# A change to a kernel

A Trainium2 kernel in Tile. Each change is traced through the code before it is run; then its result is given, and at the end why.

## The inputs

From the reference program:

~~~python
kernel_name = 'mk_macaron_d1_jaxref_r8_60bd49'
~~~

The reference program's inputs, by name, type and shape:

~~~text
L0_attn_x: float32 [8, 1024, 128]
L0_attn_Wk: float32 [128, 128]
L0_attn_Wq: float32 [128, 128]
L0_attn_Wv: float32 [128, 128]
L0_ffn_wqkv: float32 [2, 128, 1536]
L0_ffn_q_scale: float32 [2, 64]
L0_ffn_k_scale: float32 [2, 64]
L0_ffn_wo: float32 [2, 512, 128]
L0_ffn_ln_g: float32 [2, 128]
L0_ffn_ln_b: float32 [2, 128]
L0_ffn_w1: float32 [2, 128, 682]
L0_ffn_b1: float32 [2, 682]
L0_ffn_w2: float32 [2, 341, 128]
L0_ffn_b2: float32 [2, 128]
~~~

## The kernel

This version passes the check below. Parts that the changes do not touch are left out, as marked.

~~~python
import math
from contextlib import ExitStack
import numpy as np
import concourse.bass as bass
import concourse.tile as tile
from concourse import mybir
from concourse.masks import make_identity
F32 = mybir.dt.float32
F32R = mybir.dt.float32r
BF16 = mybir.dt.bfloat16
AF = mybir.ActivationFunctionType
ALU = mybir.AluOpType
AX = mybir.AxisListType
PSUM = bass.MemoryType.PSUM
DRAM = bass.MemoryType.DRAM
P = 128
N = 1024
CH = 256
NCH = N // CH
HEADS = 8
EPS = 1e-5
MASKED = -1e25
LN_SHIFT = 20
def run_mixed(*unit_lists):
    keyed = []
    for o, units in enumerate(unit_lists):
        for i, u in enumerate(units):
            keyed.append(((i + 0.5) / len(units), o, i, u))
    for _, _, _, u in sorted(keyed, key=lambda e: e[:3]):
        u()
class Kernel:
    def __init__(self, tc, a):
        self.tc, self.nc, self.a = tc, tc.nc, a
        self.NB = a["x"].shape[0]
    def mm3(self, out, w, x, start, stop):
        (wh, wl), (xh, xl) = w, x
# ... lines 37 to 50 stand in the diff
    def split(self, src, hi, lo, eng=None):
        self.nc.scalar.copy(hi, src)
        (eng or self.nc.gpsimd).tensor_tensor(lo, src, hi.bitcast(F32), ALU.subtract)
    def run(self):
        tc, nc, a = self.tc, self.nc, self.a
        with ExitStack() as ctx:
            c = ctx.enter_context(tc.tile_pool(name="consts", bufs=1))
            self.dram = ctx.enter_context(tc.tile_pool(name="dram", bufs=1, space=DRAM))
            self.ident = c.tile([P, P], F32, name="ident")
            make_identity(nc, self.ident)
            self.identb = c.tile([P, P], BF16, name="identb")
# ... lines 62 to 73 stand in the diff
            for i in range(2):
                m = c.tile([P, 4, P], BF16, name=f"mask{i}")
                nc.vector.tensor_copy(m, mf[:, i].unsqueeze(1).to_broadcast([P, 4, P]))
                self.masks.append(m)
            cmf = c.tile([P, P], F32, name="cmf")
# ... lines 79 to 85 stand in the diff
            self.ym = [self.dram.tile([P, N], F32, name=f"ym_{b}") for b in range(B)]
# ... lines 87 to 96 stand in the diff
            self.ffn(xin, self.x1, prelude=True)
            self.exp_tables()
            self.causal()
            self.ffn(self.x2, xout, prelude=False)
    def exp_tables(self):
        self.tc.keep_in_program_order(self.nc.scalar.preload_act_table_set("natural_log_exp_and_others"))
    def ln_rows(self, xt, n, pool, name):
        nc = self.nc
        st = pool.tile([P, n, 6], F32, tag="ln_st", name=f"{name}_st")
        mv = pool.tile([P, n, 2], F32, tag="ln_mv", name=f"{name}_mv")
        v = pool.tile([P, n], F32, tag="ln_v", name=f"{name}_v")
        z = pool.tile([P, n, P], F32, tag="ln_z", bufs=1, name=f"{name}_z")
        for i in range(n):
            nc.vector.bn_stats(st[:, i], xt[:, i])
        for i in range(n):
            nc.vector.bn_aggr(mv[:, i], st[:, i])
        nc.vector.tensor_scalar(v, mv[:, :, 1], EPS, None, ALU.add)
        r = self.rsqrt(pool, v, n, 0, name)
        for i in range(n):
            nc.vector.tensor_scalar(z[:, i], xt[:, i], mv[:, i, 0:1], r[:, i : i + 1], ALU.subtract, ALU.mult)
        return z
    def rows_to_y0(self, z, b, j, pool, ps, name):
        nc = self.nc
        p = ps.tile([P, 512], F32, tag="c", name=f"{name}_p")
        for i in range(4):
            nc.tensor.transpose(p[:, i * P : (i + 1) * P], z[:, i], self.ident)
        s = pool.tile([P, 512], F32, tag="yn", name=f"{name}_s")
        nc.scalar.copy(s, p)
        y, o = self.y[0][b], 512 * j
        nc.sync.dma_start(y[0:64, o : o + 512], s[0:64])
# ... lines 127 to 133 stand in the diff
            fl = lo.rearrange("p a b -> p (a b)") if len(shape) == 3 else lo
            for o in range(0, cols, 512):
# ... lines 136 to 148 stand in the diff
        elif part == "B":
# ... lines 150 to 168 stand in the diff
        ctx = ExitStack()
        sb = lambda name, bufs=1: ctx.enter_context(tc.tile_pool(name=name, bufs=bufs))
        wp = sb("fw")
        pa = self.pa = sb("fa", 2)
        pb = sb("fb", 2)
        pc = sb("fc", 2)
# ... lines 175 to 187 stand in the diff
                if (b, c) == (0, 0):
# ... lines 189 to 198 stand in the diff
                s["qH"] = pa.tile([P, 4, CH], F32, tag="qH", name=f"qH_{tag}")
                s["kH"] = pa.tile([P, 4, CH + 64], F32, tag="kH", name=f"kH_{tag}")
            def proj(X, half):
                def f():
                    wh, wl = s["w"]["wqk"]
                    p = ps.tile([P, 2, CH], F32, tag="a", bufs=3, name=f"p{X}{half}_{tag}")
                    for si in range(2):
                        i = 4 * X + 2 * half + si
                        self.mm3(p[:, si], (wh[:, i], wl[:, i]), (s["hh"], s["hl"]), True, True)
                    s[f"p{X}{half}"] = p
                return f
# ... lines 210 to 270 stand in the diff
                    wh, wl = s["w"]["wv"]
                    if bi == 0:
                        s["V"] = pa.tile([P, 2, 8, 65], F32, tag="V", bufs=3, name=f"V_{tag}")
                        s["Vs"] = pa.tile([P, 2, 8, 65], F32, tag="Vs", bufs=3, name=f"Vs_{tag}")
                        nc.gpsimd.memset(s["V"][:, :, :, 64:65], 1.0)
                    V, Vs = s["V"], s["Vs"]
                    p = ps.tile([P, 512], F32, tag="a", bufs=3, name=f"pv{bi}_{tag}")
                    t = slice(bi * P, (bi + 1) * P)
                    hh, hl = s["hh"][:, t], s["hl"][:, t]
                    nc.tensor.matmul(p, hh, wh, start=True, stop=False)
                    nc.tensor.matmul(p, hh, wl, start=False, stop=False)
# ... lines 282 to 305 stand in the diff
                return [rot(0), norm(0), vproj(0), vproj(1)]
            return [kfin]
        def u1_units(n):
            ci, bi = divmod(n, 2)
            l, b, c = chunks[ci]
            s = st[ci]
            tag = f"{l}_{b}_{c}_{bi}"
            d = s[f"b{bi}"] = {}
            def scores(hg):
                def f():
                    if hg == 0:
                        d["mx"] = pb.tile([P, 8], F32, tag="mx", name=f"mx_{tag}")
                    sp = ps.tile([P, 4, P], F32, tag="s", bufs=2, name=f"s{hg}_{tag}")
                    m = self.masks[1 if (c == 0 and bi == 0) else 0]
                    nc.tensor.matmul(sp.rearrange("p a b -> p (a b)"), self.identb, m.rearrange("p a b -> p (a b)"), start=True, stop=False)
                    for j in range(4):
                        g, par = j, hg
                        r = slice(64 * par, 64 * par + 64)
                        for w in range(2):
                            o = (2 * bi + w) * 64
                            nc.tensor.matmul(sp[64 * w : 64 * w + 64, j], s["qH"][r, g, o : o + 64], s["kH"][r, g, o : o + P],
                                             start=False, stop=(j == 3))
                    nc.vector.tensor_reduce(d["mx"][:, 4 * hg : 4 * hg + 4], sp, AX.X, ALU.max)
                    d[f"s{hg}"] = sp
                return f
            def exps(hg):
                def f():
                    sp = d.pop(f"s{hg}")
                    rq = s["rq"][:, :, bi * 8 + 4 * hg : bi * 8 + 4 * hg + 4]
                    nb = pb.tile([P, 4], F32, tag="nb", name=f"nb{hg}_{tag}")
                    nc.vector.tensor_tensor(nb, d["mx"][:, 4 * hg : 4 * hg + 4], rq[:, 1], ALU.mult)
                    pr = pb.tile([P, 4, P], F32, tag="P", bufs=4, name=f"P{hg}_{tag}")
                    for j in range(4):
                        nc.scalar.activation(pr[:, j], sp[:, j], AF.Exp, scale=rq[:, 0, j : j + 1], bias=nb[:, j : j + 1])
                    d[f"P{hg}"] = pr
                return f
            return [scores(0), exps(0), scores(1), exps(1)]
        def u2_units(n):
            ci, bi = divmod(n, 2)
            l, b, c = chunks[ci]
            s = st[ci]
            tag = f"{l}_{b}_{c}_{bi}"
            d = s[f"b{bi}"]
            def tr(hg):
                def f():
                    pr = d.pop(f"P{hg}")
                    pt = ps.tile([P, 4, P], F32, tag="t", bufs=2, name=f"pt{hg}_{tag}")
                    for j in range(4):
                        nc.tensor.transpose(pt[:, j], pr[:, j], self.ident)
                    t = pb.tile([P, 4, P], F32, tag="PT", bufs=3, name=f"PT{hg}_{tag}")
                    nc.scalar.copy(t, pt)
                    d[f"PT{hg}"] = t
                return f
            def pv(hg):
                def f():
                    o = ps.tile([P, 4, 65], F32, tag="t", bufs=2, name=f"O{hg}_{tag}")
                    if hg == 0:
# ... lines 363 to 370 stand in the diff
                    rc = pb.tile([P, 4], F32, tag="rc", name=f"rc{hg}_{tag}")
                    nc.vector.reciprocal(rc, o[:, :, 64])
                    nc.vector.tensor_tensor(d["on"][:, 4 * hg : 4 * hg + 4], o[:, :, 0:64], rc.unsqueeze(2).to_broadcast([P, 4, 64]), ALU.mult)
                return f
            return [tr(0), pv(0), tr(1), pv(1)]
        def u3_units(n):
            ci, bi = divmod(n, 2)
            l, b, c = chunks[ci]
            s = st[ci]
            tag = f"{l}_{b}_{c}_{bi}"
            d = s[f"b{bi}"]
            def f():
                if bi == 0:
                    s["OTh"] = pb.tile([P, 4, CH], F32R, tag="OTh", name=f"OTh_{tag}")
                    s["OTl"] = pb.tile([P, 4, CH], F32R, tag="OTl", name=f"OTl_{tag}")
                on = d.pop("on").rearrange("p a b -> p (a b)")
                pt = ps.tile([P, 4, P], F32, tag="t", bufs=2, name=f"ot_{tag}")
                for i in range(4):
                    nc.tensor.transpose(pt[:, i], on[:, i * P : (i + 1) * P], self.ident)
                h, lo = s["OTh"][:, :, bi * P : (bi + 1) * P], s["OTl"][:, :, bi * P : (bi + 1) * P]
                nc.scalar.copy(h, pt)
                nc.vector.tensor_tensor(lo, pt, h.bitcast(F32), ALU.subtract)
            return [f]
        def c0_units(ci):
            l, b, c = chunks[ci]
            s = st[ci]
            j, o = c // 2, (c % 2) * CH
            def f():
                if "wo" not in s["w"]:
# ... lines 400 to 411 stand in the diff
                for i in range(4):
# ... lines 413 to 418 stand in the diff
            return [f]
        def c_units(l, b, j):
            d = {}
# ... lines 422 to 440 stand in the diff
                nc.tensor.transpose(p, d.pop("r"), self.ident)
                rt = pc.tile([4, P], F32, tag="lrt", name=f"lrt_{tag}")
                nc.vector.tensor_copy(rt, p)
                rd = dr.tile([1, 4 * P], F32, tag="lrd", name=f"lrd_{tag}")
                nc.sync.dma_start(rd.rearrange("a (b c) -> (a b) c", b=4), rt)
# ... lines 446 to 458 stand in the diff
                self.ffn_weights(w, l, "C", wp, ps)
            vec = w["vec"]
            d = {}
# ... lines 462 to 473 stand in the diff
                p = ps.tile([P, 512], F32, tag="a", bufs=3, name=f"w1_{i}_{tag}")
                self.mm3(p, (wh[:, i], wl[:, i]), (d["zh"], d["zl"]), True, True)
                return p
# ... lines 477 to 483 stand in the diff
                def f():
# ... lines 485 to 492 stand in the diff
                    wh, wl = w["w2"]
                    self.mm3(d["p"], (wh[:, m], wl[:, m]), (uh, ul), m == 0, m == 2)
                return f
            def down():
                p = d.pop("p")
                yn = pc.tile([P, 512], F32, tag="yn", name=f"yn_{tag}")
                nc.vector.scalar_tensor_tensor(yn, p, vec[:, 1:2], d["ym"], ALU.add, ALU.add)
# ... lines 500 to 503 left out
                else:
                    xt = pc.tile([P, 4, P], F32, tag="xt", bufs=1, name=f"xt_{tag}")
                    nc.sync.dma_start(xt, xin[b][512 * j : 512 * j + 512, :].rearrange("(i p) d -> p i d", p=P))
                    pt = ps.tile([P, 4, P], F32, tag="t", bufs=2, name=f"yt_{tag}")
                    for i in range(4):
                        nc.tensor.transpose(pt[:, i], yn[:, i * P : (i + 1) * P], self.ident)
                    nc.vector.scalar_tensor_tensor(xt, pt, 0.5, xt, ALU.mult, ALU.add)
                    nc.sync.dma_start(xout[b][512 * j : 512 * j + 512, :].rearrange("(i p) d -> p i d", p=P), xt)
            return [zl, gate, up(0), up(1), up(2), down]
        def pre_units(b, j):
            def f():
                xt = pc.tile([P, 4, P], F32, tag="xt", bufs=1, name=f"px_{b}_{j}")
                nc.sync.dma_start(xt, xin[b][512 * j : 512 * j + 512, :].rearrange("(i p) d -> p i d", p=P))
                z = self.ln_rows(xt, 4, pc, f"pz_{b}_{j}")
                self.rows_to_y0(z, b, j, pc, ps, f"py_{b}_{j}")
            return [f]
# ... lines 520 to 536 stand in the diff
                    units.append(u1_units(2 * c0 + t - 5))
                if 0 <= t - 6 < nl:
                    units.append(u2_units(2 * c0 + t - 6))
                if 0 <= t - 7 < nl:
                    units.append(u3_units(2 * c0 + t - 7))
                if t >= 9 and (t - 9) % 2 == 0 and (t - 9) // 2 < cpl:
# ... lines 543 to 553 stand in the diff
    def causal(self):
        tc, nc, a, B = self.tc, self.nc, self.a, self.NB
        ctx = ExitStack()
        wp = ctx.enter_context(tc.tile_pool(name="cw", bufs=1))
        pa = ctx.enter_context(tc.tile_pool(name="ca", bufs=2))
        ps = ctx.enter_context(tc.tile_pool(name="cps", bufs=2, space=PSUM))
        W = {}
        for nm in ("Wq", "Wk"):
            st = wp.tile([P, P], F32, name=f"st{nm}")
            nc.sync.dma_start(st, a[nm])
            hi = wp.tile([P, P], F32R, name=f"{nm}h")
            lo = wp.tile([P, P], F32R, name=f"{nm}l")
            self.split(st, hi, lo)
            W[nm] = (hi, lo)
        wv = wp.tile([P, P], F32, name="wv")
        nc.sync.dma_start(wv, a["Wv"])
        isd = 1.0 / math.sqrt(P)
        st = [dict() for _ in range(B)]
        def prep(b):
            s = st[b]
            def ln():
                s["x"] = pa.tile([P, 8, P], F32, tag="x", name=f"cx_{b}")
                nc.sync.dma_start(s["x"], self.x1[b].rearrange("(i p) d -> p i d", p=P))
                s["z"] = self.ln_rows(s["x"], 8, pa, f"cz_{b}")
                for nm in ("zT",):
                    s[nm] = pa.tile([P, N], F32, tag=nm, name=f"{nm}_{b}")
                for nm in ("zh", "zl"):
                    s[nm] = pa.tile([P, N], F32R, tag=nm, bufs=1, name=f"c{nm}_{b}")
                for nm in ("qh", "ql", "kh", "kl"):
                    s[nm] = pa.tile([P, N], F32R, tag=nm, name=f"c{nm}_{b}")
                s["V"] = pa.tile([P, 8, P], F32, tag="V", name=f"cV_{b}")
            def tz(i):
                def f():
                    p = ps.tile([P, 512], F32, tag="c", name=f"cp{i}_{b}")
                    for k in range(4):
                        nc.tensor.transpose(p[:, k * P : (k + 1) * P], s["z"][:, 4 * i + k], self.ident)
                    o = slice(512 * i, 512 * i + 512)
                    nc.scalar.copy(s["zT"][:, o], p)
                    self.split(s["zT"][:, o], s["zh"][:, o], s["zl"][:, o])
                return f
            def qk(nm, h, lo, i):
# ... lines 595 to 610 left out
        def blocks(b):
            s = st[b]
            units = []
            s["x2"] = None
            def score(i):
                def f():
# ... lines 617 to 627 left out
                    pr = pa.tile([P, N], F32, tag="P", name=f"cP{i}_{b}")
# ... lines 629 to 632 left out
            def out(i):
                def f():
                    pr, sm = s.pop(f"P{i}")
                    pt = pa.tile([P, 8, P], F32, tag="PT", name=f"cPT{i}_{b}")
                    for o in range(0, i + 1, 4):
                        m = min(4, i + 1 - o)
                        p = ps.tile([P, 4, P], F32, tag="c", name=f"ct{i}{o}_{b}")
                        for k in range(m):
                            nc.tensor.transpose(p[:, k], pr[:, (o + k) * P : (o + k + 1) * P], self.ident)
                        nc.vector.tensor_copy(pt[:, o : o + m], p[:, :m])
                    po = ps.tile([P, P], F32, tag="c", name=f"co{i}_{b}")
                    for k in range(i + 1):
                        nc.tensor.matmul(po, pt[:, k], s["V"][:, k], start=k == 0, stop=k == i)
                    rc = pa.tile([P, 1], F32, tag="rc", name=f"crc{i}_{b}")
                    nc.vector.reciprocal(rc, sm)
                    nc.vector.scalar_tensor_tensor(s["x"][:, i], po, rc, s["x"][:, i], ALU.mult, ALU.add)
                return f
            def fin():
                nc.sync.dma_start(self.x2[b].rearrange("(i p) d -> p i d", p=P), s["x"])
                z = self.ln_rows(s["x"], 8, pa, f"cy_{b}")
                for j in range(2):
                    self.rows_to_y0(z[:, 4 * j : 4 * j + 4], b, j, pa, ps, f"cyy{j}_{b}")
            for i in range(8):
                units.append(score(i))
                if i:
                    units.append(out(i - 1))
            return units + [out(7), fin]
        run_mixed(prep(0))
        for b in range(B):
            run_mixed(blocks(b), prep(b + 1) if b + 1 < B else [])
# ... lines 663 to 665 left out
def constants():
    half = np.arange(0, 64, 2, dtype=np.float32)
    inv = (np.float32(1.0) / np.power(np.float32(10000.0), half / np.float32(64))).astype(np.float32)
    t = np.arange(N, dtype=np.float32)
    fr = (t[:, None] * inv[None, :]).astype(np.float32)
    base = ((half + np.float32(0.4 * 64)) / np.float32(1.4 * 64)).astype(np.float32)
    power = ((t - N // 2) / np.float32(32)).astype(np.float32)
# ... lines 673 to 682 stand in the diff
    lm[:, 0] = np.tile(m, (2, 1))
    lm[:, 1] = lm[:, 0]
# ... lines 685 to 697 stand in the diff
    b1_ = np.zeros((L, 2, 384), np.float32)
    b1_[:, :, :hid] = b1.reshape(L, 2, hid)
# ... lines 700 to 714 stand in the diff
    import concourse.bacc as bacc
    from concourse.bass_utils import run_bass_kernel_spmd
    g = {k.replace("L0_attn_", "").replace("L0_ffn_", ""): np.asarray(v) for k, v in inputs.items()}
    arrays = layout(**g)
    arrays.update(constants())
    nc = bacc.Bacc("TRN2", target_bir_lowering=False, num_devices=1)
    aps, feed = {}, {}
    for name, v in arrays.items():
        feed[f"in_{name}_dram"] = v
        aps[name] = nc.dram_tensor(f"in_{name}_dram", v.shape, mybir.dt.from_np(v.dtype), kind="ExternalInput").ap()
    aps["out"] = nc.dram_tensor("out_0_dram", arrays["x"].shape, F32, kind="ExternalOutput").ap()
# ... lines 726 to 729 left out
~~~

## The check

Each version is built for the chip and then run in the instruction-level simulator with its race detector on. The run must end, and the outputs must be finite and agree with the reference within bounds. A version can fail by a data race, a semaphore race, a deadlock, NaN or inf, wrong values, a read of memory that it has not written, or a refusal by the build. The simulator fills memory that was never written with NaN and refuses most reads of bytes that still belong to an earlier tile. Tile gives a tile its slot at its first write; tiles of one tag take their slots in the order in which the code first writes them, while other ready work may be reordered; a deadlock over slots is found when the kernel is built.

## Change 1, to the kernel above

~~~diff
--- before.py
+++ after.py
@@ -37,14 +37,14 @@
         self.nc.tensor.matmul(out, wh, xh, start=start, stop=False)
         self.nc.tensor.matmul(out, wh, xl, start=False, stop=False)
         self.nc.tensor.matmul(out, wl, xh, start=False, stop=stop)
-    def rsqrt(self, pool, v, n, shift, name):
+    def rsqrt(self, pool, v, n, shift, name, sq=None):
         nc = self.nc
-        t = pool.tile([P, n], F32, tag="rs_t", name=f"{name}_t")
-        y = pool.tile([P, n], F32, tag="rs_y", name=f"{name}_y")
-        r = pool.tile([P, n], F32, tag="rs_r", name=f"{name}_r")
+        t = pool.tile([P, n], F32, tag=f"rs_t{n}", name=f"{name}_t")
+        y = pool.tile([P, n], F32, tag=f"rs_y{n}", name=f"{name}_y")
+        r = pool.tile([P, n], F32, tag=f"rs_r{n}", name=f"{name}_r")
         nc.scalar.activation(t, v, AF.Ln, scale=float(2.0**shift))
         nc.scalar.activation(y, t, AF.Exp, scale=-0.5, bias=self.half_shift[:, 0:1] if shift else 0.0)
-        nc.vector.tensor_tensor(t, y, y, ALU.mult)
+        (sq or nc.vector).tensor_tensor(t, y, y, ALU.mult)
         nc.vector.scalar_tensor_tensor(t, t, -0.5, v, ALU.mult, ALU.mult)
         nc.vector.scalar_tensor_tensor(r, t, 1.5, y, ALU.add, ALU.mult)
         return r
@@ -62,12 +62,12 @@
             nc.vector.tensor_copy(self.identb, self.ident)
             self.center = c.tile([P, P], F32, name="center")
             nc.vector.tensor_scalar(self.center, self.ident, -1.0 / P, None, ALU.add)
-            self.ones = c.tile([P, 2], F32, name="ones")
-            nc.vector.memset(self.ones, 1.0 / P)
             self.half_shift = c.tile([P, 1], F32, name="half_shift")
             nc.vector.memset(self.half_shift, 0.5 * LN_SHIFT * math.log(2.0))
-            self.sel = c.tile([P, 4], F32, name="sel")
+            self.sel = c.tile([P, 8], F32, name="sel")
             nc.sync.dma_start(self.sel, a["sel"])
+            self.blocks = c.tile([P, P], F32, name="blocks")
+            nc.sync.dma_start(self.blocks, a["blocks"])
             self.masks = []
             mf = c.tile([P, 2, P], F32, name="mf")
             nc.sync.dma_start(mf, a["lmask"])
@@ -79,7 +79,7 @@
             nc.sync.dma_start(cmf, a["cmask"])
             self.cmask = c.tile([P, P], BF16, name="cmask")
             nc.vector.tensor_copy(self.cmask, cmf)
-            zero = c.tile([P, 1], F32, name="zero")
+            zero = c.tile([P, 4, 64], F32, name="zero")
             nc.vector.memset(zero, 0.0)
             B = self.NB
             self.y = [[self.dram.tile([P, N + 1], F32, name=f"y{k}_{b}") for b in range(B)] for k in range(2)]
@@ -87,10 +87,13 @@
             self.z = [self.dram.tile([P, N], F32, name=f"z_{b}") for b in range(B)]
             self.x1 = [self.dram.tile([N, P], F32, name=f"x1_{b}") for b in range(B)]
             self.x2 = [self.dram.tile([N, P], F32, name=f"x2_{b}") for b in range(B)]
-            for k in range(2):
-                for b in range(B):
-                    nc.sync.dma_start(self.y[k][b][64:P, 0:1], zero[64:P, :])
-                    nc.sync.dma_start(self.y[k][b][0:64, N : N + 1], zero[0:64, :])
+            self.kd = [self.dram.tile([P, 4, 64 + N], F32, name=f"kd_{b}") for b in range(B)]
+            self.vt = [self.dram.tile([64, 8, 65], F32, name=f"vt_{b}") for b in range(B)]
+            for b in range(B):
+                for k in range(2):
+                    nc.sync.dma_start(self.y[k][b][64:P, 0:1], zero[64:P, 0, 0:1])
+                    nc.sync.dma_start(self.y[k][b][0:64, N : N + 1], zero[0:64, 0, 0:1])
+                nc.sync.dma_start(self.kd[b][:, :, 0:64], zero)
             xin = [a["x"][b] for b in range(B)]
             xout = [a["out"][b] for b in range(B)]
             self.exp_tables()
@@ -127,7 +130,7 @@
         nc.sync.dma_start(y[64:P, o + 1 : o + 513], s[64:P])
     def ffn_weights(self, w, l, part, wp, ps):
         nc, a = self.nc, self.a
-        def load(name, src, cols, shape, scale=None):
+        def load(name, src, cols, shape):
             hi = wp.tile(shape, F32R, tag=name + "h", name=f"{name}h{l}")
             lo = wp.tile(shape, F32R, tag=name + "l", name=f"{name}l{l}")
             fh = hi.rearrange("p a b -> p (a b)") if len(shape) == 3 else hi
@@ -136,13 +139,11 @@
                 n = min(512, cols - o)
                 st = self.pa.tile([P, 512], F32, tag="pr", bufs=6, name=f"st_{name}{l}_{o}")
                 nc.sync.dma_start(st[:, :n], src[:, o : o + n])
-                if scale is not None:
-                    nc.vector.tensor_scalar(st[:, :n], st[:, :n], scale, None, ALU.mult)
                 self.split(st[:, :n], fh[:, o : o + n], fl[:, o : o + n], nc.vector)
             w[name] = (hi, lo)
         if part == "A":
-            vec = wp.tile([P, 4], F32, tag="vecA", name=f"vecA{l}")
-            nc.sync.dma_start(vec, a["vec"][l][:, 0:4])
+            vec = wp.tile([P, 8], F32, tag="vecA", name=f"vecA{l}")
+            nc.sync.dma_start(vec, a["vec"][l][:, 0:8])
             w["vecA"] = vec
             load("wqk", a["wqk"][l], 1024, [P, 8, P])
             load("wv", a["wv"][l], 512, [P, 512])
@@ -150,19 +151,26 @@
             load("wo", a["wo"][l], 512, [P, 4, P])
         else:
             vec = wp.tile([P, 10], F32, tag="vec", name=f"vec{l}")
-            nc.sync.dma_start(vec, a["vec"][l][:, 4:14])
+            nc.sync.dma_start(vec, a["vec"][l][:, 8:18])
             w["vec"] = vec
-            load("w1", a["w1"][l], 768, [P, 6, P], scale=vec[:, 0:1])
             load("w2", a["w2"][l], 384, [P, 3, P])
+            w1h = wp.tile([P, 6, P], F32R, tag="w1h", name=f"w1h{l}")
+            w1l = wp.tile([P, 6, P], F32R, tag="w1l", name=f"w1l{l}")
             b1 = wp.tile([P, 6], F32, tag="b1", name=f"b1_{l}")
-            pb = ps.tile([P, 512], F32, tag="c", name=f"pb{l}")
             for h in range(2):
-                st = self.pa.tile([P, 512], F32, tag="pr", bufs=6, name=f"st_b{l}_{h}")
+                st = self.pa.tile([P, 512], F32, tag="pr", bufs=6, name=f"st_w1{l}_{h}")
                 nc.sync.dma_start(st[:, :384], a["w1"][l][:, h * 384 : (h + 1) * 384])
+                pb = ps.tile([P, 6], F32, tag="c", name=f"pb{l}_{h}")
                 for m in range(3):
-                    i = 3 * h + m
-                    nc.tensor.matmul(pb[:, 2 * i : 2 * i + 2], st[:, m * P : (m + 1) * P], vec[:, 2:4], start=True, stop=True)
-            nc.vector.tensor_tensor(b1, pb[:, 0:12].rearrange("p (m two) -> p m two", two=2)[:, :, 0], vec[:, 4:10], ALU.add)
+                    nc.tensor.matmul(pb[:, 2 * m : 2 * m + 2], st[:, m * P : (m + 1) * P], vec[:, 2:4], start=True, stop=True)
+                nc.vector.tensor_tensor(b1[:, 3 * h : 3 * h + 3], pb.rearrange("p (m two) -> p m two", two=2)[:, :, 0], vec[:, 4 + 3 * h : 7 + 3 * h], ALU.add)
+                sg = self.pa.tile([P, 512], F32, tag="pr", bufs=6, name=f"sg_w1{l}_{h}")
+                nc.vector.tensor_scalar(sg[:, :384], st[:, :384], vec[:, 0:1], None, ALU.mult)
+                pc = ps.tile([P, 3, P], F32, tag="c", name=f"pw1{l}_{h}")
+                nc.tensor.matmul(pc.rearrange("p a b -> p (a b)"), self.center, sg[:, :384], start=True, stop=True)
+                nc.scalar.copy(w1h[:, 3 * h : 3 * h + 3], pc)
+                nc.vector.tensor_tensor(w1l[:, 3 * h : 3 * h + 3], pc, w1h[:, 3 * h : 3 * h + 3].bitcast(F32), ALU.subtract)
+            w["w1"] = (w1h, w1l)
             w["b1"] = b1
     def ffn(self, xin, xout, prelude):
         tc, nc, a, B = self.tc, self.nc, self.a, self.NB
@@ -175,13 +183,26 @@
         ps = ctx.enter_context(tc.tile_pool(name="fps", bufs=1, space=PSUM))
         dr = ctx.enter_context(tc.tile_pool(name="fdr", bufs=4, space=DRAM))
         W = {}
-        chunks = [(l, b, c) for l in range(2) for b in range(B) for c in range(NCH)]
+        chunks = [(l, b, 2 * cp + c) for l in range(2) for cp in range(2) for b in range(B) for c in range(2)]
         st = [dict() for _ in chunks]
-        H2, YT = {}, {}
+        H2, YT, TB, HC = {}, {}, {}, {}
+        def tables(l, c):
+            t = pa.tile([P, 8, 2, CH], F32, tag="tb", name=f"tb_{l}_{c}")
+            vec = W[l]["vecA"]
+            for X in range(2):
+                for T in range(2):
+                    raw = pa.tile([P, 2, CH], F32, tag="pr", bufs=6, name=f"tr_{l}_{c}_{X}{T}")
+                    nc.sync.dma_start(raw, a["tabs"][:, 2 * X + T, :, c * CH : (c + 1) * CH])
+                    for half in range(2):
+                        i = 4 * X + ((0, 3), (1, 2))[T][half]
+                        for sub in range(2):
+                            k = 4 * X + 2 * half + sub
+                            nc.vector.tensor_scalar(t[:, i, sub], raw[:, sub], vec[:, k : k + 1], None, ALU.mult)
+            return t
         def a_units(ci, part):
             l, b, c = chunks[ci]
             s = st[ci]
-            prev = st[ci - 1] if c else None
+            prev = st[ci - 1] if c % 2 else None
             units = []
             tag = f"{l}_{b}_{c}"
             def head():
@@ -189,10 +210,11 @@
                     W[l] = {}
                     self.ffn_weights(W[l], l, "A", wp, ps)
                 s["w"] = W[l]
+                if b == 0:
+                    TB[c] = tables(l, c)
+                s["tb"] = TB[c]
                 h = pa.tile([P, CH], F32, tag="h", name=f"h_{tag}")
                 nc.sync.dma_start(h, self.y[l][b][:, c * CH : (c + 1) * CH])
-                s["tb"] = pa.tile([P, 4, CH], F32, tag="tb", name=f"tb_{tag}")
-                nc.sync.dma_start(s["tb"], a["tabs"][:, :, c * CH : (c + 1) * CH])
                 s["hh"] = pa.tile([P, CH], F32R, tag="hh", name=f"hh_{tag}")
                 s["hl"] = pa.tile([P, CH], F32R, tag="hl", name=f"hl_{tag}")
                 self.split(h, s["hh"], s["hl"])
@@ -210,61 +232,49 @@
             def rot(X):
                 def f():
                     p0, p1 = s.pop(f"p{X}0"), s.pop(f"p{X}1")
-                    vec, tb = s["w"]["vecA"], s["tb"]
-                    C = tb[:, 2 * X].unsqueeze(1).to_broadcast([P, 2, CH])
-                    S = tb[:, 2 * X + 1].unsqueeze(1).to_broadcast([P, 2, CH])
-                    s1, s2 = vec[:, 2 * X : 2 * X + 1], vec[:, 2 * X + 1 : 2 * X + 2]
+                    tb = s["tb"]
                     sq = []
                     for i, p in enumerate((p0, p1)):
                         q = pa.tile([P, 2, CH], F32, tag="sq", bufs=3, name=f"sq{X}{i}_{tag}")
                         nc.scalar.activation(q, p, AF.Square)
                         sq.append(q)
                     t = []
-                    for i, (p, sc, T) in enumerate(((p0, s1, C), (p0, s1, S), (p1, s2, S), (p1, s2, C))):
-                        r = pa.tile([P, 2, CH], F32, tag="kk" if X and i in (0, 3) else "pr", bufs=4 if X and i in (0, 3) else 6, name=f"t{X}{i}_{tag}")
-                        nc.vector.scalar_tensor_tensor(r, p, sc, T, ALU.mult, ALU.mult)
+                    for i, p in enumerate((p0, p0, p1, p1)):
+                        r = pa.tile([P, 2, CH], F32, tag="pr", bufs=6, name=f"t{X}{i}_{tag}")
+                        nc.vector.tensor_tensor(r, p, tb[:, 4 * X + i], ALU.mult)
                         t.append(r)
+                    ro = pa.tile([P, 2, 2, CH], F32, tag="ro", bufs=3, name=f"ro{X}_{tag}")
+                    ss = pa.tile([P, CH], F32, tag="ss", name=f"ss{X}_{tag}")
                     nc.gpsimd.tensor_tensor(sq[0], sq[0], sq[1], ALU.add)
-                    nc.gpsimd.tensor_tensor(t[0], t[0], t[2], ALU.subtract)
-                    nc.gpsimd.tensor_tensor(t[3], t[3], t[1], ALU.add)
-                    s[f"ss{X}"] = sq[0]
-                    s[f"r{X}"] = (t[0], t[3])
+                    nc.gpsimd.tensor_tensor(ss, sq[0][:, 0], sq[0][:, 1], ALU.add)
+                    nc.gpsimd.tensor_tensor(ro[:, 0], t[0], t[2], ALU.subtract)
+                    nc.gpsimd.tensor_tensor(ro[:, 1], t[3], t[1], ALU.add)
+                    s[f"ss{X}"], s[f"ro{X}"] = ss, ro
                     if X == 0:
-                        for half in range(2):
-                            for e in range(2):
-                                nc.sync.dma_start(s["qH"][half::2, 2 * e : 2 * e + 2, :], t[3 * half][64 * e : 64 * e + 64])
+                        qd = dr.tile([P, 4, CH], F32, tag="qd", name=f"qd_{tag}")
+                        nc.sync.dma_start(qd, ro.rearrange("p a b t -> p (a b) t"))
+                        nc.sync.dma_start(s["qH"], qd.rearrange("p q t -> (p q) t").rearrange("(g p) t -> p g t", p=P))
                 return f
             def norm(X):
                 def f():
                     ss = s.pop(f"ss{X}")
-                    pn = ps.tile([P, 2, 8], F32, tag="a", bufs=3, name=f"pn{X}_{tag}")
-                    for bi in range(2):
-                        for si in range(2):
-                            if X:
-                                o = pn[:, bi, 4 * si : 4 * si + 4]
-                            else:
-                                o = pn[:, bi].rearrange("p (r e s) -> p s e r", r=2, e=2)[:, si]
-                            nc.tensor.matmul(o, ss[:, si, bi * P : (bi + 1) * P], self.sel, start=True, stop=True)
-                    v = pa.tile([P, 16], F32, tag="nv", name=f"nv{X}_{tag}")
-                    nc.vector.tensor_scalar(v, pn.rearrange("p a b -> p (a b)"), 1e-24, None, ALU.max)
-                    r = self.rsqrt(pa, v, 16, LN_SHIFT, f"n{X}_{tag}")
                     if X == 0:
+                        pn = ps.tile([P, 2, 8], F32, tag="a", bufs=3, name=f"pn{X}_{tag}")
+                        for bi in range(2):
+                            nc.tensor.matmul(pn[:, bi], ss[:, bi * P : (bi + 1) * P], self.sel, start=True, stop=True)
+                        v = pa.tile([P, 16], F32, tag="nv", name=f"nv{X}_{tag}")
+                        nc.vector.tensor_scalar(v, pn.rearrange("p a b -> p (a b)"), 1e-24, None, ALU.max)
+                        r = self.rsqrt(pa, v, 16, LN_SHIFT, f"n{X}_{tag}")
                         rq = pa.tile([P, 2, 16], F32, tag="rq", bufs=4, name=f"rq_{tag}")
                         nc.vector.tensor_scalar(rq[:, 0], r, 8.0, None, ALU.mult)
                         nc.vector.tensor_scalar(rq[:, 1], r, -8.0, None, ALU.mult)
                         s["rq"] = rq
                     else:
-                        pt = ps.tile([8, 2, P], F32, tag="a", bufs=3, name=f"pt_{tag}")
-                        for bi in range(2):
-                            nc.tensor.transpose(pt[:, bi], r[:, bi * 8 : bi * 8 + 8], self.ident)
-                        rt = pa.tile([8, 2 * P], F32, tag="rt", name=f"rt_{tag}")
-                        nc.vector.tensor_copy(rt, pt.rearrange("p a b -> p (a b)"))
-                        rd = dr.tile([8, 2 * P], F32, tag="rd", name=f"rd_{tag}")
-                        nc.sync.dma_start(rd, rt)
-                        rb = pa.tile([P, 2, CH], F32, tag="rb", name=f"rb_{tag}")
-                        for si in range(2):
-                            nc.sync.dma_start(rb[:, si], rd[4 * si : 4 * si + 4].unsqueeze(1).to_broadcast([4, 32, CH]))
-                        s["rb"] = rb
+                        pn = ps.tile([P, CH], F32, tag="a", bufs=3, name=f"pn{X}_{tag}")
+                        nc.tensor.matmul(pn, self.blocks, ss, start=True, stop=True)
+                        v = pa.tile([P, CH], F32, tag="kv", bufs=1, name=f"kv_{tag}")
+                        nc.vector.tensor_scalar(v, pn, 1e-24, None, ALU.max)
+                        s["rb"] = self.rsqrt(pa, v, CH, LN_SHIFT, f"n{X}_{tag}", nc.gpsimd)
                 return f
             def vproj(bi):
                 def f():
@@ -282,24 +292,23 @@
                     nc.tensor.matmul(p, hl, wh, start=False, stop=True)
                     nc.scalar.copy(V[:, bi, :, 0:64], p.rearrange("p (h d) -> p h d", h=8))
                     if bi == 0:
-                        if prev is None:
+                        if c == 0:
                             nc.gpsimd.memset(Vs[0:64, 0], 0.0)
                         else:
-                            nc.sync.dma_start(Vs[0:64, 0], prev["V"][64:P, 1])
+                            nc.sync.dma_start(Vs[0:64, 0], prev["V"][64:P, 1] if prev else self.vt[b])
                     else:
                         nc.sync.dma_start(Vs[0:64, 1], V[64:P, 0])
                         nc.sync.dma_start(Vs[64:P], V[0:64])
+                        if c == 1:
+                            nc.sync.dma_start(self.vt[b], V[64:P, 1])
                 return f
             def kfin():
-                t, rb = s.pop("r1"), s.pop("rb")
+                ro, rb = s.pop("ro1"), s.pop("rb")
                 for half in range(2):
-                    nc.gpsimd.tensor_tensor(t[half], t[half], rb, ALU.mult)
-                    for e in range(2):
-                        nc.sync.dma_start(s["kH"][half::2, 2 * e : 2 * e + 2, 64:], t[half][64 * e : 64 * e + 64])
-                if prev is None:
-                    nc.gpsimd.memset(s["kH"][:, :, 0:64], 0.0)
-                else:
-                    nc.vector.tensor_copy(s["kH"][:, :, 0:64], prev["kH"][:, :, CH:])
+                    nc.gpsimd.tensor_tensor(ro[:, half], ro[:, half], rb.unsqueeze(1).to_broadcast([P, 2, CH]), ALU.mult)
+                kd = self.kd[b]
+                nc.sync.dma_start(kd[:, :, 64 + c * CH : 64 + (c + 1) * CH], ro.rearrange("p a b t -> p (a b) t"))
+                nc.sync.dma_start(s["kH"], kd.rearrange("p q t -> (p q) t").rearrange("(g p) t -> p g t", p=P)[:, :, c * CH : (c + 1) * CH + 64])
             if part == 0:
                 return [head, proj(1, 0), proj(1, 1), rot(1), norm(1), proj(0, 0), proj(0, 1)]
             if part == 1:
@@ -363,8 +372,7 @@
                         d["on"] = pb.tile([P, 8, 64], F32, tag="On", name=f"On_{tag}")
                     t = d.pop(f"PT{hg}")
                     for j in range(4):
-                        e, si = j // 2, j % 2
-                        hd = 4 * si + 2 * e + hg
+                        hd = 2 * j + hg
                         for w in range(2):
                             V = s["V"] if w else s["Vs"]
                             nc.tensor.matmul(o[64 * w : 64 * w + 64, j], t[:, j, 64 * w : 64 * w + 64], V[:, bi, hd], start=True, stop=True)
@@ -400,12 +408,13 @@
                     self.ffn_weights(s["w"], l, "B", wp, ps)
                 if c % 2 == 0:
                     YT[l, b, j] = y = pc.tile([P, 513], F32, tag="yt", name=f"yt_{l}_{b}_{j}")
-                    nc.sync.dma_start(y, self.y[l][b][:, 512 * j : 512 * j + 513])
+                    nc.sync.dma_start(y[0:64, 0:512], self.y[l][b][0:64, 512 * j : 512 * j + 512])
+                    nc.sync.dma_start(y[64:P], self.y[l][b][64:P, 512 * j : 512 * j + 513])
                     H2[l, b, j] = h2 = pc.tile([P, 513], F32, tag="h2", name=f"h2_{l}_{b}_{j}")
                     if j == 0:
                         nc.vector.memset(h2[64:P, 0:1], 0.0)
                     else:
-                        nc.vector.tensor_copy(h2[64:P, 0:1], H2[l, b, 0][64:P, 512:513])
+                        nc.vector.tensor_copy(h2[64:P, 0:1], HC[l, b][64:P])
                 y, h2 = YT[l, b, j], H2[l, b, j]
                 wh, wl = s["w"]["wo"]
                 p = ps.tile([P, CH], F32, tag="c", name=f"wo_{l}_{b}_{c}")
@@ -413,6 +422,9 @@
                     self.mm3(p, (wh[:, i], wl[:, i]), (s["OTh"][:, i], s["OTl"][:, i]), i == 0, i == 3)
                 nc.vector.tensor_tensor(h2[0:64, o : o + CH], p[0:64], y[0:64, o : o + CH], ALU.add)
                 nc.vector.tensor_tensor(h2[64:P, o + 1 : o + CH + 1], p[64:P], y[64:P, o + 1 : o + CH + 1], ALU.add)
+                if c == 1:
+                    HC[l, b] = hc = pc.tile([P, 1], F32, tag="hc", bufs=B, name=f"hc_{l}_{b}")
+                    nc.vector.tensor_copy(hc[64:P], h2[64:P, 512:513])
                 for k in ("OTh", "OTl", "V", "Vs", "qH", "rq", "hh", "hl", "tb"):
                     if k != "V":
                         s.pop(k, None)
@@ -422,19 +434,17 @@
             tag = f"{l}_{b}_{j}"
             h2 = H2[l, b, j]
             def stats():
-                p = ps.tile([P, 512], F32, tag="c", name=f"ce_{tag}")
-                nc.tensor.matmul(p, self.center, h2[:, 0:512], start=True, stop=True)
-                d["d"] = pc.tile([P, 512], F32, tag="d", name=f"d_{tag}")
-                nc.scalar.copy(d["d"], p)
-                d["sq"] = pc.tile([P, 512], F32, tag="sq", bufs=1, name=f"lsq_{tag}")
-                nc.scalar.activation(d["sq"], p, AF.Square)
-            def var():
-                p = ps.tile([P, 4, 2], F32, tag="c", name=f"va_{tag}")
-                sq = d.pop("sq")
+                p = ps.tile([P, 4, P], F32, tag="c", name=f"ce_{tag}")
                 for i in range(4):
-                    nc.tensor.matmul(p[:, i], sq[:, i * P : (i + 1) * P], self.ones, start=True, stop=True)
+                    nc.tensor.transpose(p[:, i], h2[:, i * P : (i + 1) * P], self.ident)
+                bs = pc.tile([P, 4, 6], F32, tag="bs", name=f"bs_{tag}")
+                mv = pc.tile([P, 4, 2], F32, tag="bmv", name=f"mv_{tag}")
+                for i in range(4):
+                    nc.vector.bn_stats(bs[:, i], p[:, i])
+                for i in range(4):
+                    nc.vector.bn_aggr(mv[:, i], bs[:, i])
                 v = pc.tile([P, 4], F32, tag="lv", name=f"lv_{tag}")
-                nc.vector.tensor_scalar(v, p[:, :, 0], EPS, None, ALU.add)
+                nc.vector.tensor_scalar(v, mv[:, :, 1], EPS, None, ALU.add)
                 d["r"] = self.rsqrt(pc, v, 4, 0, f"l_{tag}")
             def bc():
                 p = ps.tile([4, P], F32, tag="c", name=f"lt_{tag}")
@@ -446,13 +456,13 @@
                 d["rb"] = pc.tile([P, 512], F32, tag="lrb", bufs=1, name=f"lrb_{tag}")
                 nc.sync.dma_start(d["rb"], rd.to_broadcast([P, 512]))
             def z():
-                dd = d.pop("d")
-                nc.vector.tensor_tensor(dd, dd, d.pop("rb"), ALU.mult)
+                dd = pa.tile([P, 512], F32, tag="pr", bufs=6, name=f"z_{tag}")
+                nc.gpsimd.tensor_tensor(dd, h2[:, 0:512], d.pop("rb"), ALU.mult)
                 o = slice(512 * j, 512 * j + 512)
                 nc.sync.dma_start(self.z[b][:, o], dd)
                 nc.sync.dma_start(self.ym[b][0:64, o], h2[0:64, 0:512])
                 nc.sync.dma_start(self.ym[b][64:P, o], h2[64:P, 1:513])
-            return [stats, var, bc, z]
+            return [stats, bc, z]
         def mlp_units(l, b, j):
             w = W[l]
             if "w1" not in w:
@@ -462,12 +472,12 @@
             tag = f"{l}_{b}_{j}"
             def zl():
                 o = slice(512 * j, 512 * j + 512)
-                z = pc.tile([P, 512], F32, tag="d", name=f"zz_{tag}")
+                z = pa.tile([P, 512], F32, tag="pr", bufs=6, name=f"zz_{tag}")
                 nc.sync.dma_start(z, self.z[b][:, o])
-                d["ym"] = pc.tile([P, 512], F32, tag="ymt", name=f"ymt_{tag}")
+                d["ym"] = pc.tile([P, 512], F32, tag="yt", name=f"ymt_{tag}")
                 nc.sync.dma_start(d["ym"], self.ym[b][:, o])
-                d["zh"] = pc.tile([P, 512], F32R, tag="zh", name=f"zh_{tag}")
-                d["zl"] = pc.tile([P, 512], F32R, tag="zl", name=f"zl_{tag}")
+                d["zh"] = pb.tile([P, 512], F32R, tag="P", bufs=4, name=f"zh_{tag}")
+                d["zl"] = pb.tile([P, 512], F32R, tag="P", bufs=4, name=f"zl_{tag}")
                 self.split(z, d["zh"], d["zl"])
             def w1(i):
                 wh, wl = w["w1"]
@@ -477,7 +487,7 @@
             def gate():
                 for m in range(3):
                     p = w1(3 + m)
-                    g = pc.tile([P, 512], F32, tag="g", bufs=3, name=f"g{m}_{tag}")
+                    g = pb.tile([P, 512], F32, tag="PT", bufs=3, name=f"g{m}_{tag}")
                     nc.scalar.activation(g, p, AF.Gelu, bias=w["b1"][:, 3 + m : 4 + m])
                     d[f"g{m}"] = g
             def up(m):
@@ -485,8 +495,8 @@
                     p = w1(m)
                     g = d.pop(f"g{m}")
                     nc.vector.scalar_tensor_tensor(g, p, w["b1"][:, m : m + 1], g, ALU.add, ALU.mult)
-                    uh = pc.tile([P, 512], F32R, tag="uh", name=f"uh{m}_{tag}")
-                    ul = pc.tile([P, 512], F32R, tag="ul", name=f"ul{m}_{tag}")
+                    uh = pb.tile([P, 512], F32R, tag="On", name=f"uh{m}_{tag}")
+                    ul = pa.tile([P, 512], F32R, tag="sq", bufs=3, name=f"ul{m}_{tag}")
                     self.split(g, uh, ul)
                     if m == 0:
                         d["p"] = ps.tile([P, 512], F32, tag="t", bufs=2, name=f"w2_{tag}")
@@ -520,17 +530,15 @@
         nl = 2 * B * NCH
         cpl = B * NCH
         if prelude:
-            for j in range(2):
-                run_mixed(pre_units(0, j))
+            run_mixed(pre_units(0, 0))
         for l in range(2):
             c0 = l * cpl
             for t in range(nl + 16):
                 units = []
                 if t < nl:
                     units.append(a_units(c0 + t // 2, t % 2))
-                    _, b, c = chunks[t // 2]
-                    if prelude and l == 0 and b + 1 < B and t % 4 == 2:
-                        units.append(pre_units(b + 1, (t % 8) // 4))
+                    if prelude and l == 0 and t % 4 == 2 and t // 4 + 1 < 2 * B:
+                        units.append(pre_units((t // 4 + 1) % B, (t // 4 + 1) // B))
                 if t >= 2 and t % 2 == 0 and t // 2 - 1 < cpl:
                     units.append(a_units(c0 + t // 2 - 1, 2))
                 if 0 <= t - 5 < nl:
@@ -543,11 +551,15 @@
                     units.append(c0_units(c0 + (t - 9) // 2))
                 if t >= 12 and (t - 12) % 4 == 0 and (t - 12) // 4 < 2 * B:
                     i = (t - 12) // 4
-                    units.append(c_units(l, i // 2, i % 2))
+                    units.append(c_units(l, i % B, i // B))
                 run_mixed(*units)
-            for b in range(B):
-                for j in range(2):
-                    run_mixed(mlp_units(l, b, j))
+            order = [(b, j) for j in range(2) for b in range(B)]
+            prev = []
+            for b, j in order:
+                u = mlp_units(l, b, j)
+                run_mixed(u[:2], prev)
+                prev = u[2:]
+            run_mixed(prev)
             if l == 0:
                 self.exp_tables()
         ctx.close()
@@ -673,10 +685,13 @@
     sc = np.power(base[None, :], power[:, None]).astype(np.float32)
     c, s = np.cos(fr).astype(np.float32), np.sin(fr).astype(np.float32)
     tabs = np.stack([c * sc, s * sc, c / sc, s / sc])
-    tabs = np.tile(tabs.transpose(2, 0, 1), (4, 1, 1)).astype(np.float32)
-    sel = np.zeros((P, 4), np.float32)
+    tabs = np.tile(tabs.transpose(2, 0, 1).reshape(2, 16, 4, N).transpose(1, 2, 0, 3), (8, 1, 1, 1)).astype(np.float32)
+    sel = np.zeros((P, 8), np.float32)
+    blocks = np.zeros((P, P), np.float32)
     for i in range(P):
-        sel[i, i // 32] = 1.0
+        h = i // 16
+        sel[i, 4 * (h % 2) + h // 2] = 1.0
+        blocks[i, 16 * h : 16 * h + 16] = 1.0
     i, j = np.arange(64)[:, None], np.arange(64)[None, :]
     m = np.concatenate([np.where(i > j, MASKED, 0.0), np.where(i < j, MASKED, 0.0)], 1).astype(np.float32)
     lm = np.zeros((P, 2, P), np.float32)
@@ -685,13 +700,13 @@
     lm[:64, 1, :64] = MASKED
     i, j = np.arange(P)[:, None], np.arange(P)[None, :]
     cm = np.where(j > i, MASKED, 0.0).astype(np.float32)
-    return dict(tabs=np.ascontiguousarray(tabs), sel=sel, lmask=lm, cmask=cm)
+    return dict(tabs=np.ascontiguousarray(tabs), sel=sel, blocks=blocks, lmask=lm, cmask=cm)
 def layout(x, Wk, Wq, Wv, wqkv, q_scale, k_scale, wo, ln_g, ln_b, w1, b1, w2, b2):
     L = wqkv.shape[0]
-    qk = wqkv[:, :, :1024].reshape(L, P, 2, 2, 4, 2, 32)
-    wqk = qk.transpose(0, 1, 2, 5, 3, 4, 6).reshape(L, P, 1024)
+    qk = wqkv[:, :, :1024].reshape(L, P, 2, 8, 2, 2, 16)
+    wqk = qk.transpose(0, 1, 2, 4, 5, 3, 6).reshape(L, P, 1024)
     wv = wqkv[:, :, 1024:]
-    wo_ = wo.reshape(L, 2, 2, 2, 64, P).transpose(0, 3, 2, 1, 4, 5).reshape(L, 4, P, P).transpose(0, 2, 1, 3).reshape(L, P, 512)
+    wo_ = wo.reshape(L, 4, 2, 64, P).transpose(0, 2, 1, 3, 4).reshape(L, 4, P, P).transpose(0, 2, 1, 3).reshape(L, P, 512)
     hid = w2.shape[1]
     w1_ = np.zeros((L, P, 2, 384), np.float32)
     w1_[:, :, :, :hid] = w1.reshape(L, P, 2, hid)
@@ -700,15 +715,13 @@
     w2_ = np.zeros((L, 384, P), np.float32)
     w2_[:, :hid] = w2
     w2_ = w2_.reshape(L, 3, P, P).transpose(0, 2, 1, 3).reshape(L, P, 384)
-    vec = np.zeros((L, P, 16), np.float32)
-    vec[:, :, 0] = np.tile(q_scale[:, :32], (1, 4))
-    vec[:, :, 1] = np.tile(q_scale[:, 32:], (1, 4))
-    vec[:, :, 2] = np.tile(k_scale[:, :32], (1, 4))
-    vec[:, :, 3] = np.tile(k_scale[:, 32:], (1, 4))
-    vec[:, :, 4] = ln_g
-    vec[:, :, 5] = b2
-    vec[:, :, 6] = ln_b
-    vec[:, :, 8:14] = b1_.reshape(L, 6, P).transpose(0, 2, 1)
+    vec = np.zeros((L, P, 20), np.float32)
+    for X, sc in enumerate((q_scale, k_scale)):
+        vec[:, :, 4 * X : 4 * X + 4] = np.tile(sc.reshape(L, 4, 16).transpose(0, 2, 1), (1, 8, 1))
+    vec[:, :, 8] = ln_g
+    vec[:, :, 9] = b2
+    vec[:, :, 10] = ln_b
+    vec[:, :, 12:18] = b1_.reshape(L, 6, P).transpose(0, 2, 1)
     d = dict(x=x, Wk=Wk, Wq=Wq, Wv=Wv, wqk=wqk, wv=wv, wo=wo_, w1=w1_.reshape(L, P, 768), w2=w2_, vec=vec)
     return {k: np.ascontiguousarray(v) for k, v in d.items()}
 def kernel(**inputs):
~~~

### Trace

1. Hunks in order.
 - `rsqrt`: tags become `rs_t{n}`, `rs_y{n}`, `rs_r{n}`, with an optional engine for the square.
 - Constants: `ones` removed, `sel` [P,8], `blocks` [P,P], `zero` [P,4,64].
 - New DRAM tiles `kd` [P,4,1088] and `vt` [64,8,65].
 - `ffn_weights`: vec columns moved; w1 scaled, centred through PSUM tag "c", then split.
 - `chunks` reordered to (l, cp, b, c); scaled tables `tb` [P,8,2,CH]; `rot`, `norm`, `vproj` and `kfin` rewritten with `ro`, `ss`, `kv`, `qd`.
 - `pv` head index, the `yt` load and the `hc` carry.
 - LN statistics by transpose plus `bn_stats`; z from raw h2.
 - MLP tiles moved onto tags "pr", "yt", "P", "PT", "On", "sq"; MLP pipelined across (b, j).
 - Host layouts.

2. Does the new weight order agree with the rotary? `reshape(L, P, 2, 8, 2, 2, 16)` with `transpose(0, 1, 2, 4, 5, 3, 6)` gives block 4X+2half+sub, with partition 16h+i and feature 32half+16sub+i. `tabs` becomes [128,4,2,N] with i = p%16 and frequency 16sub+i. In `tables`, T=0 fills slots 0 and 3 (cos) and T=1 fills slots 1 and 2 (sin). The scale column is k=4X+2half+sub, and `sc.reshape(L, 4, 16)` stores exactly that. The products are p0·C, p0·S, p1·S, p1·C, so `ro[:, 0]` is t0−t2 and `ro[:, 1]` is t3+t1. Agrees.

3. Where do q and k land? A row of `qd` or `kd` is 4p+q = 64h+4i+q, so g = h//2 and the partition is 64(h%2)+4i+q. Scores read `r = 64*par` with g=j, which is head 2j+hg. The permutation inside a head is shared by q and k. `sel[i, 4*(h%2)+h//2]` gives column 4hg+j, which `rq` slices. `hd = 2*j + hg` picks the natural V head, and `wo.reshape(L, 4, 2, 64, P)` transposed to (hg, j) matches `on` index 4hg+j. Closes.

4. Does the k normalisation cover all 64 features? `ss` adds half and sub; `blocks` is a symmetric 16-wide block matrix, so each partition gets its head's sum. The output [P,256] fp32 is 1 KiB, inside one bank. GpSimd squares `y` in SBUF, so PSUM is not involved. At the clamp 1e-24, y is 1e12 and y² is 1e24, which is finite.

5. Is every byte of the `kd` window written? Column 64+t holds time t. For c=0, columns 0:64 come from `zero` and 64:320 from this `kfin`. For c=2 the window is 512:832, where 512:576 came from c=1, earlier in code for that b. For c=3 it ends at 1088, the tile width. At l=1, columns are overwritten from c=0 upward, and tracked dependencies order them. `vt[b]` is written at c=1 from `V[64:P, 1]`, ones column included, and read at c=2. For odd c, `st[ci - 1]` is the same b and c−1.

6. Is y0 written before it is read, with only `pre_units(0, 0)` ahead? Pair m starts at t=4m, while pre m is emitted at t=4(m−1)+2 with (m%B, m//B), the same b and j as the pair. For j=0, rows 64:P of columns 0:513 are written by pre j=0 and the zero column. Rows 0:64 of column 512 belong to j=1 and are not yet written; the split load `y[0:64, 0:512]` skips them. The adds read `y[0:64, o:o+CH]`, at most 512. The suspicion of an early read closes.

7. Does the carry survive? At c=1, o=256, so h2 rows 64:P are written through column 512 and `hc[64:P]` copies that column. Only `HC[l, b][64:P]` is read. There are B slots for B carries. `c_units` i runs at t=12+4i; chunk 2i+1's `c0` ran at t=11+4i, and both use b=i%B, j=i//B. The last is t=8B+8, below 8B+16.

8. LayerNorm: transposing h2 puts tokens on partitions, and `bn_stats` over 128 features gives the variance; `r` keeps its [token, block] form for `bc`. The z left uncentred is repaired by `center` applied to g·w1, because Σ h·(w−mean w) equals Σ (h−mean h)·w. Vec columns 8,9,10,12:18 become local 0,1,2,4:10; local column 3 is zero. The bias matmuls write all six `pb` columns, each a single non-accumulating group. The centred subtract has one PSUM input. Legal.

9. Slots. `tb`, 2 slots: TB[0] and TB[1] serve all b. TB[2] is written at t=4B, after the last use of TB[0] at 4B−3; TB[3] at 4B+2, after TB[1]'s last use at 4B−1. `ro`, 3 slots: the order is ro1(0), ro0(0), ro1(1), ro0(1). The fourth can take the slot of ro1(0), whose `kfin` is emitted at t=2, ahead of t=3.

10. A blocked write: `qH`(ci+2) is first written at t=2ci+5, but qH(ci) is last read by scores at t=2ci+6. Can that cycle? Those scores need `kH`(ci), emitted at t=2ci+2, and nothing from chunk ci+2. While the DMA into `qH` waits, `ro` is already released by the copy to `qd`. Other ready work may be reordered past it. `kH`(ci+2) likewise waits on scores in the same t that do not need it. No cycle.

11. MLP pipeline order: up0(prev), zl(next), up1, up2, gate(next), down(prev). "P" holds two zh/zl pairs in 4 slots. "PT" has 3; gate(next) follows up2(prev), so all are free. "yt" holds two ymt in 2. PSUM "t" holds `d["p"]` and the output transpose, 2 slots. All tiles sharing those tags are 2048 bytes, or fit the 2052-byte maximum.

12. Space, bytes per partition, rounded to 32. Consts: 6720. wp: 25728. pa: tb 32768, h/hh/hl 6144, qH 8192, kH 10240, sq 6144, pr 12288, ro 12288, ss 2048, rs16 384, rs256 6144, nv/rq/kv 1664, V/Vs 24960, together 123264. pb: P 8192, PT 6144, On 4096, OT 16384, small 192, together 35008. pc: yt/h2 8320, yn 4096, xt, ln_z and lrb 6144, lrt 1024, small 832, together 20416 plus 32B. The total is 211136+32B. The Trainium skill gives about 208 KiB usable (212992), so under 1.8 KiB remains for B=2. It fits on this sum, though tightly. PSUM stays 3+2+2+1 = 8 banks.

13. `self.ones` is gone; its only printed reader, `var`, is gone too. Lines 500–503, 595–610, 617–627, 629–632, 663–665 and 726–729 are left out, and nothing printed suggests a reader there.

14. No fault was found. The riskiest new access is the j=0 `yt` load before j=1 of y0 exists; `y[0:64, 0:512]` closes it. The residual risk is the narrow SBUF margin. The forecast is a pass.

Verdict before the run: it passes the check (chance of passing: 86 in 100).

### Result

The version passed the check.

## Why change 1 passed

A near version produced NaN or inf:

~~~text
NonfiniteError: y0_0_87 has 64 nan elements, 0.09746588693957114%
~~~

From that version to this one:

~~~diff
--- before.py
+++ after.py
@@ -409,5 +409,6 @@
                 if c % 2 == 0:
                     YT[l, b, j] = y = pc.tile([P, 513], F32, tag="yt", name=f"yt_{l}_{b}_{j}")
-                    nc.sync.dma_start(y, self.y[l][b][:, 512 * j : 512 * j + 513])
+                    nc.sync.dma_start(y[0:64, 0:512], self.y[l][b][0:64, 512 * j : 512 * j + 512])
+                    nc.sync.dma_start(y[64:P], self.y[l][b][64:P, 512 * j : 512 * j + 513])
                     H2[l, b, j] = h2 = pc.tile([P, 513], F32, tag="h2", name=f"h2_{l}_{b}_{j}")
                     if j == 0:
~~~

The change drops the up-front `pre_units(0, 1)`. For b=0 the j=1 prelude now runs at t=4(B-1)+2, while the j=0 `yt` load is emitted by `c0_units` at t=9. The riskiest bytes are rows 0:64 of column 512: `rows_to_y0` writes them only for j=1, through `y[0:64, o : o + 512]` with o=512.

The near version loaded `self.y[l][b][:, 512 * j : 512 * j + 513]`. Its message gives 64 NaN elements at 0.09746588693957114%. The view has 128 × 513 = 65664 elements, and 64/65664 is that share; the name starts `y0_0`, so k=0, b=0. In that view only rows 0:64 of column 512 can still be unwritten, so they are the 64 elements. A load at t=9 precedes that write only if 4B-2 exceeds 9, so the message implies B of at least 3.

The passing version loads `y[0:64, 0:512]` and `y[64:P]` separately. Rows 64:P of column 512 were written by j=0, and the add over rows 0:64 ends before column 512 in both chunks, so no printed line needs the skipped bytes. Earlier, `for j in range(2)` wrote both halves first, which protected the wide load.

The deciding rule comes from the stated check: memory never written holds NaN, and the checker refused the read. The printed adds never use the element; no chip run of the near version is shown.

The trace in hindsight. The forecast was right. Step 6 decided it: it named rows 0:64 of column 512 and closed on `y[0:64, 0:512]`, the very line the near version lacks. The SBUF sum recounts to 211136 bytes plus 32B, below about 208 KiB. Step 12 took "for B=2" as a guess; the near message implies B of at least 3, leaving at most about 1,600 bytes on that sum. Step 6 did not say that "not yet written" depends on B. Step 13 rested on left-out lines, and step 12 could not count tiles there. The pass settles the slot cycle of step 10 and the space margin.

To carry over. When a change interleaves a producer that formerly ran entirely first, recheck each load that reaches past its own block, such as a 513-column load over 512-column writes, partition half by partition half.
